# A change to a kernel

A Trainium2 kernel in raw Bass. Each change is traced through the code before it is run; then its result is given, and at the end why.

## The inputs

From the reference program:

~~~python
kernel_name = 'mk_lm_tower_d1_tok_ids512_r4_2c6bba'
~~~

The reference program's inputs, by name, type and shape:

~~~text
x: int32 [8, 256]
L0_tok_emb_2: float32 [25000, 128]
L0_tok_emb_3: float32 [25000, 128]
L0_tok_emb_4: float32 [25000, 128]
L0_tok_proj_w: float32 [128, 384]
L0_tok_proj_b: float32 [128]
L0_attn_w_qkv: float32 [384, 128]
L0_attn_b_qkv: float32 [384]
L0_attn_w_pre: float32 [8, 8]
L0_attn_w_post: float32 [8, 8]
L0_attn_w_out: float32 [128, 128]
L0_attn_b_out: float32 [128]
L0_ffn_gate_w: float32 [64, 128]
L0_ffn_w1: float32 [64, 128, 128]
L0_ffn_w3: float32 [64, 128, 128]
L0_ffn_w2: float32 [64, 128, 128]
L0_ffn_sw1: float32 [128, 352]
L0_ffn_sw3: float32 [128, 352]
L0_ffn_sw2: float32 [352, 128]
~~~

## The kernel

This version passes the check below. Parts that the changes do not touch are left out, as marked.

~~~python
import numpy as np
import concourse.bass as bass
from concourse import mybir
from contextlib import ExitStack
B, S, D = 8, 256, 128
T = B * S
NH, DH = 8, 16
P = 128
NT = T // P
TPS = S // P
VOCAB, NGRAMS = 25000, 3
E, K, IE, IS = 64, 8, 128, 352
CAP = T + P
DUMMY = E * CAP
ROW = D + E + 1
TILES = T * K // P + E
ACCS = 4
RING = 16
PAIRS = RING // 2
GROUPS = TILES // RING
PER_ACC = RING // ACCS
SHC = 512
SHM = [(0, 128), (128, 128), (256, 96)]
BIG = 3.0e38
f32, bf16, i32 = mybir.dt.float32, mybir.dt.bfloat16, mybir.dt.int32
ALU, ACT, AX = mybir.AluOpType, mybir.ActivationFunctionType, mybir.AxisListType
def wait(eng, sem, value):
    if not isinstance(value, int) or value > 0:
        eng.wait_ge(sem, value)
class Count:
    def __init__(self, eng, sem, per, n):
        self.eng, self.sem, self.per, self.base, self.k = eng, sem, per, per * n, 0
    def __call__(self, ins):
        ins.then_inc(self.sem, 1)
        self.k += 1
    def wait(self):
        wait(self.eng, self.sem, self.base + self.k)
    def end(self):
        assert self.k == self.per, (self.k, self.per)
def tower(nc, x, emb2, emb3, emb4, w1, w3, w2, sw1, sw3, sw2, proj_t, qkv_t, out_t, gate_t,
          bias_rows, bias_cols, pre_cols, post_row, rope, consts, iotas, ids, out):
    with ExitStack() as ctx:
        def sb(name, shape, dt=f32):
            return ctx.enter_context(nc.sbuf_tensor(name, shape, dt))
        def sem(name):
            return ctx.enter_context(nc.semaphore(name))
        lists = nc.dram_tensor("lists", [DUMMY + P, ROW], f32).ap()
        acc = [nc.dram_tensor(f"acc{r}", [CAP, D], f32).ap() for r in range(ACCS)]
        w13_sb = sb("w13_sb", [P, E, 2 * IE])
        w2_sb = sb("w2_sb", [P, E, D])
        sw1_sb = sb("sw1_sb", [P, IS])
        sw3_sb = sb("sw3_sb", [P, IS])
        sw2_sb = sb("sw2_sb", [P, 3, D])
        proj_sb = sb("proj_sb", [P, NGRAMS, D])
        qkv_sb = sb("qkv_sb", [P, 5, D])
        outw_sb = sb("outw_sb", [P, D])
# ... lines 57 to 63 left out
        rope_sb = sb("rope_sb", [P, 2, S])
        const_sb = sb("const_sb", [P, 3 * P + E + ROW])
        ident, ones = const_sb[:, 0:P], const_sb[:, P:2 * P]
        before = const_sb[:, 2 * P:3 * P]
        base1 = const_sb[:, 3 * P:3 * P + E]
        pad = const_sb[:, 3 * P + E:3 * P + E + ROW]
        iota_sb = sb("iota_sb", [E, TILES + 16 + E])
        tile_no, tile_lo = iota_sb[:, 0:TILES], iota_sb[:, TILES:TILES + 16]
        upto = iota_sb[:, TILES + 16:TILES + 16 + E]
        ids_sb = sb("ids_sb", [P, NT], i32)
        ones_h = sb("ones_h", [P, P], bf16)
        before_h = sb("before_h", [P, P], bf16)
        xi = sb("xi", [B, S], i32)
        xf = sb("xf", [B, S + 4])
        hash_f = sb("hash_f", [B, NGRAMS, S + 1])
        quo = sb("quo", [B, S + 1], i32)
        quo_f = sb("quo_f", [B, S + 1])
        fix = sb("fix", [B, S + 1])
# ... lines 82 to 96 left out
        vh = sb("vh", [P, 4, TPS, D])
# ... lines 98 to 112 left out
        cum = sb("cum", [P, E], bf16)
        posm = sb("posm", [P, TPS, E])
        pos8 = sb("pos8", [P, TPS, 8])
        pos = sb("pos", [P, 2, TPS, 8], i32)
        cnt = sb("cnt", [E, 1])
        ntiles = sb("ntiles", [E, 1])
        ends = sb("ends", [E, 1])
        gap = sb("gap", [E, 1])
        cmp16 = sb("cmp16", [E, 16])
        past = sb("past", [E, TILES])
        tab_e = sb("tab_e", [1, TILES + 4], i32)
        tab_off = sb("tab_off", [1, TILES], i32)
        offf = sb("offf", [1, TILES])
        tab_pad = sb("tab_pad", [1, E], i32)
        rows = sb("rows", [P, RING, ROW])
        x_t = sb("x_t", [P, 2, 2, P])
        sg = sb("sg", [P, 2, 2, IE])
        hid = sb("hid", [P, 2, 2, IE])
        hid_t = sb("hid_t", [P, 2, 2, P])
        y_sb = xn2_t[:, :].rearrange("p (r d) -> p r d", r=RING)
        sh_g = pr[:, 0, :, :].rearrange("p a s -> p (a s)")
        sh_hid = pr[:, 1:4, :, :].rearrange("p m a s -> p m (a s)")
        acc_in = w13_sb[:, :, :].rearrange("p e n -> p (e n)")[:, 0:ACCS * NT * D] \
            .rearrange("p (r t d) -> p r t d", r=ACCS, t=NT)
        ps = ctx.enter_context(nc.psum_tensor("ps", [P, 8, 512], f32))
        SC, PT, OB, M0, M1, M2 = (0, 1), (2, 3), 4, 5, 6, 7
        L = sem("loaded_x"); LC = sem("loaded_consts"); LW = sem("loaded_experts"); LS = sem("loaded_shared")
        zeroed = sem("accumulators_zeroed")
        setup = sem("setup_done"); hashed = sem("hash_step"); hash_t = sem("hash_transposed"); idx_ok = sem("indices_ready")
        idx_n = sem("indices_of_sequence"); gathered = sem("rows_gathered")
# ... lines 143 to 151 left out
        sent = [sem("rows_sent_even"), sem("rows_sent_odd")]; row_free = sem("row_buffer_free")
        c_mm = sem("counts"); tb = sem("table_step"); padded = sem("padding_written")
        shg = sem("shared_products"); sha = sem("shared_silu"); shh = sem("shared_hidden"); shy = sem("shared_out"); she = sem("shared_added")
        x_ld = [sem(f"pair_loaded{k}") for k in range(PAIRS)]
        x_tr = sem("tile_transposed"); x_ev = sem("tile_evacuated"); h_mm = sem("hidden_product"); h_si = sem("silu_done")
        h_mu = sem("hidden_ready"); h_tr = sem("hidden_transposed"); h_ev = sem("hidden_evacuated"); y_mm = sem("expert_out")
        y_ev = sem("weighted_out"); added = [sem(f"scattered{r}") for r in range(ACCS)]
        acc_ld = sem("accumulators_loaded"); fin = sem("final_step"); stored = sem("stored"); passed = sem("wait_passed")
        block = ctx.enter_context(nc.Block())
        N_SETUP, N_HASH, N_LN1, N_LN2, N_RS, N_TK, N_PS = 5, 20, 7, 8, 12, 11, 7
        def hold(eng, sem_, value):
            if not isinstance(value, int) or value > 0:
                eng.wait_ge(sem_, value)
                eng.sem_inc(passed, 1)
        def front(eng, slot):
            for s in range(NH):
                slot(0, 0, s, True, False)
            with eng.Fori(0, 3) as j:
                for par in (1, 0):
                    for s in range(NH):
                        slot(2 * j + (1 if par else 2), par, s, True, True)
            for s in range(NH):
                slot(B - 1, 1, s, False, True)
        def table(ap, engine, most):
            return nc.values_load_multi_w_load_instructions(
                ap, engines=[engine], min_val=0, max_val=most,
                skip_runtime_bounds_check_because="the tables' entries are clamped where they are made")[1]
        def write_padding(eng, nce, engine, first):
            with nce.Fori(0, 2) as g:
                at = table(tab_pad[0:1, bass.ds(16 * g + first, 16)], engine, DUMMY - P)
                for a in at:
                    eng.dma_start(lists[bass.ds(a, P), :], pad).then_inc(padded, 16)
        @block.sync
        def _(sp):
            sp.dma_start(xi[:, :], x).then_inc(L, 16)
            for dst, src in ((const_sb[:, :], consts), (iota_sb[:, :], iotas), (ids_sb[:, :], ids),
                             (proj_sb[:, :, :], proj_t.rearrange("(g p) d -> p g d", p=P)),
                             (qkv_sb[:, :, :], qkv_t.rearrange("p (a d) -> p a d", a=5)),
                             (brow[:, :, :], bias_rows[0:2].rearrange("(o a) d -> o a d", o=1)), (outb_sb[:, :], bias_rows[2:3].to_broadcast([P, D])), (bcol[:, :], bias_cols),
                             (pre_sb[:, :], pre_cols), (rope_sb[:, :, :], rope.rearrange("a p s -> p a s")),
                             (post_sb[:, :, :], post_row.to_broadcast([P, NH, D])),
                             (outw_sb[:, :], out_t), (gate_sb[:, :], gate_t)):
                sp.dma_start(dst, src).then_inc(LC, 16)
            for dst, src in ((sw1_sb[:, :], sw1), (sw3_sb[:, :], sw3),
                             (sw2_sb[:, 0:2, :], sw2[0:2 * P, :].rearrange("(m p) d -> p m d", p=P)),
                             (sw2_sb[0:IS - 2 * P, 2, :], sw2[2 * P:IS, :])):
                sp.dma_start(dst, src).then_inc(LS, 16)
            sp.wait_ge(LC, 16 * 13)
            for c in range(B):
                sp.wait_ge(gathered, 16 * TPS * NGRAMS * (c + 1))
                e = slice(E // B * c, E // B * (c + 1))
                sp.dma_start(w13_sb[:, e, 0:IE], w1[e].rearrange("e h i -> h e i")).then_inc(LW, 16)
                sp.dma_start(w13_sb[:, e, IE:2 * IE], w3[e].rearrange("e h i -> h e i")).then_inc(LW, 16)
                sp.dma_start(w2_sb[:, e, :], w2[e].rearrange("e i h -> i e h")).then_inc(LW, 16)
                if c >= B - ACCS:
                    sp.dma_start(acc[c - B + ACCS].rearrange("(a p) d -> p a d", p=P),
                                 pad[:, 0:D].rearrange("p (o d) -> p o d", o=1).to_broadcast([P, CAP // P, D])).then_inc(zeroed, 16)
            sp.dma_start(lists[DUMMY:DUMMY + P, :], pad).then_inc(padded, 16)
            sp.wait_ge(tb, 8)
            write_padding(sp, nc.sync, mybir.EngineType.SP, 0)
            sp.wait_ge(padded, 16 * (E + 1))
            for par in range(2):
                sp.wait_ge(sent[par], 16 * TPS * K * (B // 2))
            sp.wait_ge(tb, 12)
            def group(j, first):
                at = table(tab_off[0:1, bass.ds(RING * j, RING)], mybir.EngineType.SP, DUMMY)
                for r in range(RING):
                    if not first:
                        sp.wait_ge(added[r % ACCS], 16 * (PER_ACC * (j - 1) + r // ACCS + 1))
                    sp.dma_start(rows[:, r, :], lists[bass.ds(at[r], P), :]).then_inc(x_ld[r // 2], 16)
            group(0, True)
            with nc.sync.Fori(1, GROUPS) as j:
                group(j, False)
            for r in range(ACCS):
                sp.wait_ge(added[r], 16 * (TILES // ACCS))
                sp.dma_start(acc_in[:, r, :, :], acc[r][0:T, :].rearrange("(t p) d -> p t d", p=P)).then_inc(acc_ld, 16)
            for g in range(4):
                t = slice(4 * g, 4 * g + 4)
                sp.wait_ge(fin, ACCS * (g + 1))
                sp.dma_start(out.rearrange("b (c p) d -> p (b c) d", p=P)[:, t, :], h_all[:, t, :]).then_inc(stored, 16)
            sp.wait_ge(stored, 16 * 4)
        @block.gpsimd
        def _(pool):
            tables = (emb2, emb3, emb4)
            def gather(n):
                hold(pool, idx_n, n + 1)
                if not isinstance(n, int) or n > 0:
                    hold(pool, e_tr, TPS * n)
                for a in range(TPS * NGRAMS):
                    nc.gpsimd.indirect_dma_start(
                        out=emb_g[:, a, :], out_offset=None, in_=tables[a % NGRAMS],
                        in_offset=bass.IndirectOffsetOnAxis(ap=idx_cur[:, a:a + 1], axis=0)).then_inc(gathered, 16)
            def send(n, par):
                hold(pool, ps_s, N_PS * (n + 1))
                for it in range(TPS):
                    for c in range(K):
                        nc.gpsimd.indirect_dma_start(
                            out=lists, out_offset=bass.IndirectOffsetOnAxis(ap=pos[:, par, it, c:c + 1], axis=0),
                            in_=row[:, par, it, :], in_offset=None).then_inc(sent[par], 16)
            def free_rows(m):
                pool.wait_ge(sent[(m - 1) % 2] if isinstance(m, int) else m[0], 16 * TPS * K * ((m - 1) // 2 + 1 if isinstance(m, int) else m[1]))
                pool.sem_inc(row_free, 1)
            pool.sem_inc(row_free, 2)
            gather(0)
            gather(1)
            gather(2)
            gather(3)
            send(0, 0)
            with nc.gpsimd.Fori(0, 2) as j:
                gather(2 * j + 4)
                free_rows((sent[0], j + 1))
                send(2 * j + 1, 1)
                gather(2 * j + 5)
                free_rows((sent[1], j + 1))
                send(2 * j + 2, 0)
            for m in (5, 6, 7):
                free_rows(m)
                send(m, m % 2)
            pool.wait_ge(zeroed, 16 * ACCS)
            def group(j, first):
                for r in range(RING):
                    pool.wait_ge(y_ev, RING * j + r + 1)
                    if not (first and r < ACCS):
                        pool.wait_ge(added[r % ACCS], 16 * (PER_ACC * j + r // ACCS))
                    pool.sem_inc(passed, 1)
                    nc.gpsimd.indirect_dma_start(
                        out=acc[r % ACCS], out_offset=bass.IndirectOffsetOnAxis(ap=rows[:, r, ROW - 1:ROW].bitcast(i32), axis=0),
                        in_=y_sb[:, r, :], in_offset=None, compute_op=ALU.add).then_inc(added[r % ACCS], 16)
            group(0, True)
            with nc.gpsimd.Fori(1, GROUPS) as j:
                group(j, False)
        @block.tensor
        def _(pe):
            mm = nc.tensor.matmul
            def embed_transpose(n):
                wait(pe, gathered, 16 * TPS * NGRAMS * (n + 1))
                wait(pe, k_rp, 3 * n)
                wait(pe, q_rp, 3 * n)
                for it in range(TPS):
                    for g in range(NGRAMS):
                        last = nc.tensor.transpose(ps[:, (M0, M1)[it], g * P:(g + 1) * P], emb_g[:, it * NGRAMS + g, :], ident)
                    last.then_inc(e_tr, 1)
            def project(n):
                wait(pe, e_zero, 3 * (n + 1))
                for it in range(TPS):
                    o = ps[:, M0, it * P:(it + 1) * P]
                    for g in range(NGRAMS):
                        mm(o, lhsT=emb_t[:, g, it * P:(it + 1) * P], rhs=proj_sb[:, g, :], start=(g == 0), stop=False)
                    last = mm(o, lhsT=ones[0:1, :], rhs=brow[0:1, 0, :], start=False, stop=True)
                last.then_inc(e_proj, 1)
            def norm1_transpose(n):
                wait(pe, ln1, N_LN1 * (n + 1))
                for it in range(TPS):
                    last = nc.tensor.transpose(ps[:, M1, it * P:(it + 1) * P], xn[:, it, :], ident)
                last.then_inc(e_xt, 1)
# ... lines 307 to 316 left out
            def make_k(n):
                wait(pe, v_ev, n + 1)
                for a in range(2):
                    last = mm(ps[:, M0, a * S:(a + 1) * S], lhsT=qkv_sb[:, 2 + a, :], rhs=xn_t[:, :], start=True, stop=True)
                last.then_inc(k_mm, 1)
            def scores(b, par, h):
                wait(pe, q_sc, NH * b + h + 1)
                if h == 0:
                    wait(pe, k_rp, 3 * (b + 1))
                wait(pe, exd, 2 * (NH * b + h - 1))
                for it in range(TPS):
                    last = mm(ps[:, SC[h % 2], it * S:(it + 1) * S], lhsT=qh[:, h % 2, it * P:(it + 1) * P],
                              rhs=k_sb[:, par, :], start=True, stop=True)
                last.then_inc(sc_mm, 1)
            def probs_transpose(u, h):
                wait(pe, nrm, 2 * (u + 1))
                wait(pe, nra, u + 1)
                wait(pe, p_ev, u - 1)
                for jt in range(2):
                    for it in range(TPS):
                        last = nc.tensor.transpose(ps[:, PT[h % 2], jt * S + it * P:jt * S + (it + 1) * P],
                                                   pr[:, h % 4, it, jt * P:(jt + 1) * P], ident)
                last.then_inc(p_tr, 1)
# ... lines 340 to 348 left out
            def out_project(n):
                wait(pe, o_ev, n + 1)
                wait(pe, ps_s, N_PS * n)
                for it in range(TPS):
                    last = mm(ps[:, M2, it * P:(it + 1) * P], lhsT=o_t[:, it * P:(it + 1) * P], rhs=outw_sb[:, :],
                              start=True, stop=True)
                last.then_inc(o_mm, 1)
            def norm2_transpose(n, par):
                wait(pe, ln2, N_LN2 * (n + 1))
                for it in range(TPS):
                    last = nc.tensor.transpose(ps[:, M2, it * P:(it + 1) * P], row[:, par, it, 0:D], ident)
                last.then_inc(r_xt, 1)
            def gate(n):
                wait(pe, r_xe, n + 1)
                for it in range(TPS):
                    last = mm(ps[:, M2, it * E:(it + 1) * E], lhsT=xn2_cur[:, it * P:(it + 1) * P], rhs=gate_sb[:, :],
                              start=True, stop=True)
                last.then_inc(g_mm, 1)
            def rank(n):
                wait(pe, tk, N_TK * n + 5)
                wait(pe, g_ex, TPS * (n + 1))
                for it in range(TPS):
                    o = ps[:, M2, 128 + it * E:128 + (it + 1) * E]
                    mm(o, lhsT=before_h[:, :], rhs=mask[:, it, :], start=True, stop=False)
                    if it:
                        mm(o, lhsT=ones_h[:, :], rhs=mask[:, 0, :], start=False, stop=False)
                    last = mm(o, lhsT=ones_h[:, :], rhs=cum[:, :], start=False, stop=True)
                last.then_inc(rk_mm, 1)
            pe.wait_ge(LC, 16 * 13)
            pe.wait_ge(hashed, N_HASH)
            for it in range(TPS):
                for g in range(NGRAMS):
# ... lines 381 to 383 left out
            last.then_inc(hash_t, 1)
            pe.wait_ge(setup, N_SETUP)
            embed_transpose(0)
            project(0)
# ... lines 388 to 416 left out
            U = NH * B
# ... lines 418 to 421 left out
            values(U - 1, B - 1, 7)
            out_project(B - 1)
            norm2_transpose(B - 1, 1)
            gate(B - 1)
            rank(B - 1)
            pe.wait_ge(ps_s, N_PS * B)
            mm(ps[0:E, M0, 0:1], lhsT=cum[:, :], rhs=ones_h[:, 0:1], start=True, stop=True)
            mm(ps[0:1, M1, 0:E], lhsT=ones_h[:, 0:1], rhs=cum[:, :], start=True, stop=True).then_inc(c_mm, 1)
            pe.wait_ge(tb, 4)
            mm(ps[0:E, M2, 0:1], lhsT=upto, rhs=ntiles[:, :], start=True, stop=True).then_inc(c_mm, 1)
            pe.wait_ge(tb, 9)
            mm(ps[0:1, M0, 0:TILES], lhsT=ones[0:E, 0:1], rhs=past[:, :], start=True, stop=True)
            mm(ps[0:1, M1, 0:TILES], lhsT=gap[:, :], rhs=past[:, :], start=True, stop=True).then_inc(c_mm, 1)
            pe.wait_ge(LS, 16 * 4)
            pe.wait_ge(r_xe, B)
            def shared(c):
                for m, (lo, w) in enumerate(SHM):
                    k = 3 * c + m
                    wait(pe, shh, k - 1)
                    for a, wt in enumerate((sw1_sb, sw3_sb)):
                        last = mm(ps[0:w, 2 * (m % 2) + a, :], lhsT=wt[:, lo:lo + w], rhs=xn2_t[:, bass.ds(c * SHC, SHC)],
                                  start=True, stop=True)
                    last.then_inc(shg, 1)
                    if m == 1:
                        wait(pe, shh, k)
                wait(pe, shh, 3 * c + 3)
                wait(pe, she, c)
                for t in range(SHC // P):
                    for m, (lo, w) in enumerate(SHM):
                        last = mm(ps[:, OB, t * P:(t + 1) * P], lhsT=sh_hid[0:w, m, t * P:(t + 1) * P], rhs=sw2_sb[0:w, m, :],
                                  start=(m == 0), stop=(m == 2))
                last.then_inc(shy, 1)
            for c in range(T // SHC):
                shared(c)
            pe.wait_ge(she, T // SHC)
            pe.wait_ge(LW, 16 * 24)
            pe.wait_ge(tb, 12)
            def tile_transpose(q, k, j):
                wait(pe, x_ld[k], 32 * (j + 1))
                wait(pe, x_ev, q - 1)
                for t in range(2):
                    last = nc.tensor.transpose(ps[:, k % 2, t * P:(t + 1) * P], rows[:, 2 * k + t, 0:D], ident)
                last.then_inc(x_tr, 1)
            def hidden(q, k, e):
                wait(pe, x_ev, q + 1)
                wait(pe, h_mu, q - 1)
                for t in range(2):
                    last = mm(ps[:, 2 + k % 2, t * 2 * IE:(t + 1) * 2 * IE], lhsT=x_t[:, k % 2, t, :],
                              rhs=w13_sb[:, bass.ds(e[t], 1), :].rearrange("p a n -> p (a n)"), start=True, stop=True)
                last.then_inc(h_mm, 1)
            def hidden_transpose(q, k):
                wait(pe, h_mu, q + 1)
                wait(pe, h_ev, q - 1)
                for t in range(2):
                    last = nc.tensor.transpose(ps[:, 4 + k % 2, t * P:(t + 1) * P], hid[:, k % 2, t, :], ident)
                last.then_inc(h_tr, 1)
            def down(q, k, e):
                wait(pe, h_ev, q + 1)
                wait(pe, y_ev, 2 * (q - 1))
                for t in range(2):
                    last = mm(ps[:, 6 + k % 2, t * D:(t + 1) * D], lhsT=hid_t[:, k % 2, t, :],
                              rhs=w2_sb[:, bass.ds(e[t], 1), :].rearrange("p a n -> p (a n)"), start=True, stop=True)
                last.then_inc(y_mm, 1)
            def group(j, first, last):
                q = PAIRS * j
                n = RING + (2 if last else 4)
                e = table(tab_e[0:1, bass.ds(RING * j, n)], mybir.EngineType.PE, E - 1)
                if first:
                    tile_transpose(0, 0, 0)
                    tile_transpose(1, 1, 0)
                    hidden(0, 0, e[2:4])
                for k in range(PAIRS):
                    if not (last and k >= PAIRS - 2):
                        tile_transpose(q + k + 2, (k + 2) % PAIRS, j + (k + 2) // PAIRS)
                    if not (last and k == PAIRS - 1):
                        hidden(q + k + 1, (k + 1) % PAIRS, e[2 * k + 4:2 * k + 6])
                    hidden_transpose(q + k, k)
                    if not (first and k == 0):
                        down(q + k - 1, (k - 1) % PAIRS, e[2 * k:2 * k + 2])
                if last:
                    down(q + PAIRS - 1, PAIRS - 1, e[RING:RING + 2])
# ... lines 503 to 507 left out
        def _(act):
            copy = ACT.Copy
            def embed_evac(n):
                for it in range(TPS):
                    wait(act, e_tr, TPS * n + it + 1)
                    if it == 0:
                        wait(act, e_proj, n)
                    nc.scalar.activation(emb_t[:, :, it * P:(it + 1) * P],
                                         ps[:, (M0, M1)[it], 0:NGRAMS * P].rearrange("p (g t) -> p g t", g=NGRAMS), copy).then_inc(e_ev, 1)
            def norm1_evac(n):
                wait(act, e_xt, n + 1)
                wait(act, k_mm, n)
                nc.scalar.activation(xn_t[:, :], ps[:, M1, 0:S], copy).then_inc(e_xe, 1)
            def exps(u, h):
                wait(act, mx, u + 1)
                wait(act, p_tr, u - 3)
                for it in range(TPS):
                    nc.scalar.activation(pr[:, h % 4, it, :], ps[:, SC[h % 2], it * S:(it + 1) * S], ACT.Exp,
                                         bias=neg_max[:, h % 4, it:it + 1], scale=-1.0,
                                         accum_out=total[:, h % 4, it:it + 1]).then_inc(exd, 1)
            def scale_q(b, par, h):
                u = NH * b + h
                if h == 0:
                    wait(act, q_rp, 3 * (b + 1))
                wait(act, sc_mm, u - 1)
                nc.scalar.activation(qh[:, h % 2, :], q_sb[:, par, :], copy, scale=npre[:, h:h + 1]).then_inc(q_sc, 1)
            def normalise_half(u, h):
                wait(act, nrm, 2 * u + 1)
                nc.scalar.activation(pr[:, h % 4, 1, :], pr[:, h % 4, 1, :], copy, scale=inv[:, h % 4, 1:2]).then_inc(nra, 1)
            def probs_evac(u, h):
                wait(act, p_tr, u + 1)
                wait(act, pv, u - 1)
                nc.scalar.activation(pr_t[:, h % 2, :], ps[:, PT[h % 2], :], copy).then_inc(p_ev, 1)
            def attended_evac(n):
                wait(act, pv, NH * (n + 1))
                nc.scalar.activation(o_t[:, :], ps[:, OB, 0:S], copy).then_inc(o_ev, 1)
            def norm2_evac(n):
                wait(act, r_xt, n + 1)
                nc.scalar.activation(xn2_t[:, bass.ds(n * S, S)], ps[:, M2, 0:S], copy)
                nc.scalar.activation(xn2_cur[:, :], ps[:, M2, 0:S], copy).then_inc(r_xe, 1)
            def gate_exps(n):
                wait(act, tk, N_TK * n + 6)
                for it in range(TPS):
                    nc.scalar.activation(ex[:, it, :], ps[:, M2, it * E:(it + 1) * E], ACT.Exp,
                                         bias=ntop[:, it:it + 1], scale=1.0).then_inc(g_ex, 1)
            embed_evac(0)
            norm1_evac(0)
            act.wait_ge(setup, N_SETUP)
            scale_q(0, 0, 0)
            def slot(b, par, s, embeds, routes):
# ... lines 558 to 578 left out
            U = NH * B
            normalise_half(U - 1, 7)
            probs_evac(U - 2, 6)
            probs_evac(U - 1, 7)
            attended_evac(B - 1)
            norm2_evac(B - 1)
            gate_exps(B - 1)
            act.wait_ge(tb, 8)
            write_padding(act, nc.scalar, mybir.EngineType.Activation, E // 2)
            for c in range(T // SHC):
                for m, (lo, w) in enumerate(SHM):
                    wait(act, shg, 3 * c + m + 1)
                    wait(act, shh, 3 * c + m)
                    nc.scalar.activation(sh_g[0:w, :], ps[0:w, 2 * (m % 2), :], ACT.Silu).then_inc(sha, 1)
            def silu(q, k):
                wait(act, h_mm, q + 1)
                wait(act, h_mu, q - 1)
                nc.scalar.activation(sg[:, k % 2, :, :], ps[:, 2 + k % 2, :].rearrange("p (t a n) -> p t a n", t=2, a=2)[:, :, 0, :],
                                     ACT.Silu).then_inc(h_si, 1)
            def hid_evac(q, k):
                wait(act, h_tr, q + 1)
                wait(act, y_mm, q - 1)
                nc.scalar.activation(hid_t[:, k % 2, :, :].rearrange("p t n -> p (t n)"), ps[:, 4 + k % 2, 0:2 * P], copy).then_inc(h_ev, 1)
            def group(j, last):
                for k in range(PAIRS):
                    if not (last and k == PAIRS - 1):
                        silu(PAIRS * j + k + 1, (k + 1) % PAIRS)
                    hid_evac(PAIRS * j + k, k)
# ... lines 607 to 612 left out
        def _(dve):
            v = nc.vector
            def rsqrt(n, first, last):
                st = Count(dve, rs, N_RS, n)
                c = slice(first, last)
# ... lines 618 to 632 left out
            def indices(n):
                if not isinstance(n, int) or n > 0:
                    wait(dve, gathered, 16 * TPS * NGRAMS * n)
                    v.tensor_scalar(idx_cur[:, :], idx_all[:, bass.ds(n, 1), :].rearrange("p o a -> p (o a)"), 0, None, ALU.add).then_inc(idx_n, 1)
                else:
                    v.tensor_copy(idx_cur[:, :], idx_all[:, 0, :]).then_inc(idx_n, 1)
            def edges(n):
                wait(dve, e_ev, TPS * (n + 1))
                v.memset(emb_t[:, 0:3, 0:1], 0.0).then_inc(e_zero, 1)
                v.memset(emb_t[:, 1:3, S - 1:S], 0.0).then_inc(e_zero, 1)
                v.memset(emb_t[:, 2:3, 1:2], 0.0).then_inc(e_zero, 1)
# ... lines 644 to 655 left out
            def scale1(n):
                st = Count(dve, ln1, N_LN1, n)
                st.k = 5
                wait(dve, e_xt, n)
                for it in range(TPS):
                    st(v.tensor_scalar(xn[:, it, :], ps[:, M0, it * D:(it + 1) * D], mv[:, it, 0:1], nt[:, 1, it:it + 1], ALU.subtract, ALU.mult))
                st.end()
            def evac_v(n, par):
                wait(dve, v_mm, n + 1)
                v.tensor_scalar(v_sb[:, par, :, :].rearrange("p t d -> p (t d)"), ps[:, M0, 0:TPS * D], 0.0, None, ALU.add).then_inc(v_ev, 1)
            def rotate(n, par, src_sem, sem_, bank, dst, col):
                st = Count(dve, sem_, 3, n)
# ... lines 668 to 680 left out
            def scale_v(u, par, h):
                wait(dve, pv, u - 3)
                v.tensor_tensor(vh[:, h % 4, :, :], v_sb[:, par, :, :],
                                post_sb[:, h:h + 1, :].to_broadcast([P, TPS, D]), ALU.mult).then_inc(v_sc, 1)
            def maxima(u, h):
                wait(dve, sc_mm, u + 1)
                wait(dve, exd, 2 * (u - 3))
                v.tensor_reduce(neg_max[:, h % 4, :], ps[:, SC[h % 2], :].rearrange("p (t s) -> p t s", t=TPS), AX.X, ALU.min).then_inc(mx, 1)
            def normalise(u, h):
                wait(dve, exd, 2 * (u + 1))
                v.reciprocal(inv[:, h % 4, :], total[:, h % 4, :]).then_inc(nrm, 1)
                wait(dve, nrm, 2 * u + 1)
                v.tensor_scalar(pr[:, h % 4, 0, :], pr[:, h % 4, 0, :], inv[:, h % 4, 0:1], None, ALU.mult).then_inc(nrm, 1)
            def moments2(n):
                st = Count(dve, ln2, N_LN2, n)
# ... lines 696 to 727 left out
            def weigh(n, par):
                st = Count(dve, tk, N_TK, n)
                st.k = 6
                wait(dve, g_ex, TPS * (n + 1))
                for it in range(TPS):
                    st(v.scalar_tensor_tensor(out=ex[:, it, :], in0=ex[:, it, :], scalar=1.0, in1=mask[:, it, :], op0=ALU.mult, op1=ALU.mult,
                                              accum_out=wsum[:, 0, it:it + 1]))
                st.wait()
                st(v.reciprocal(wsum[:, 1, :], wsum[:, 0, :]))
                st.wait()
                for it in range(TPS):
                    st(v.tensor_scalar(row[:, par, it, D:D + E], ex[:, it, :], wsum[:, 1, it:it + 1], None, ALU.mult))
                st.end()
            def place(n, par):
                st = Count(dve, ps_s, N_PS, n)
                rk = ps[:, M2, 128:128 + TPS * E].rearrange("p (t e) -> p t e", t=TPS)
                wait(dve, rk_mm, n + 1)
                st(v.tensor_tensor(posm[:, :, :], rk, base1.rearrange("p (o e) -> p o e", o=1).to_broadcast([P, TPS, E]), ALU.add))
                st(v.tensor_tensor(cum[:, :], cum[:, :], mask[:, 0, :], ALU.add))
                st.wait()
                st(v.tensor_tensor(posm[:, :, :], posm[:, :, :], mask[:, :, :], ALU.mult))
                st(v.tensor_tensor(cum[:, :], cum[:, :], mask[:, 1, :], ALU.add))
                hold(dve, ps_s, st.base + st.k)
                for it in range(TPS):
                    st(v.max(pos8[:, it, :], posm[:, it, :]))
                st.wait()
                st(v.tensor_scalar(pos[:, par, :, :], pos8[:, :, :], -1.0, None, ALU.add))
                st.end()
            hs = [0]
            def link(ins):
                hs[0] += 1
                ins.then_inc(hashed, 1)
                dve.wait_ge(hashed, hs[0])
            link(v.memset(xf[:, :], 0.0))
            dve.wait_ge(L, 16)
            link(v.tensor_copy(xf[:, 2:2 + S], xi[:, :]))
            W = S + 1
            link(v.scalar_tensor_tensor(out=hash_f[:, 0, :], in0=xf[:, 0:W], scalar=64.0, in1=xf[:, 1:1 + W], op0=ALU.mult, op1=ALU.add))
            link(v.scalar_tensor_tensor(out=hash_f[:, 1, :], in0=hash_f[:, 0, :], scalar=64.0, in1=xf[:, 2:2 + W], op0=ALU.mult, op1=ALU.add))
            def modulo(a):
                link(v.tensor_scalar(quo[:, :], a, 1.0 / VOCAB, None, ALU.mult))
                link(v.tensor_copy(quo_f[:, :], quo[:, :]))
                link(v.scalar_tensor_tensor(out=a, in0=quo_f[:, :], scalar=-float(VOCAB), in1=a, op0=ALU.mult, op1=ALU.add))
                link(v.tensor_scalar(fix[:, :], a, 0.0, float(VOCAB), ALU.is_lt, ALU.mult))
                link(v.tensor_tensor(a, a, fix[:, :], ALU.add))
                link(v.tensor_scalar(fix[:, :], a, float(VOCAB), -float(VOCAB), ALU.is_ge, ALU.mult))
                link(v.tensor_tensor(a, a, fix[:, :], ALU.add))
# ... lines 775 to 778 left out
            dve.wait_ge(hash_t, 1)
            v.tensor_copy(idx_all[:, 0:B, :].rearrange("p b a -> p (b a)"), ps[:, M2, 0:B * TPS * NGRAMS]).then_inc(idx_ok, 1)
            v.memset(idx_all[:, B, :], 0).then_inc(idx_ok, 1)
            dve.wait_ge(idx_ok, 2)
            indices(0)
            dve.wait_ge(LC, 16 * 13)
            v.tensor_scalar(npre[:, :], pre_sb[:, :], -float(DH) ** -0.5, None, ALU.mult).then_inc(setup, 1)
            v.tensor_copy(ones_h[:, :], ones).then_inc(setup, 1)
            v.tensor_copy(before_h[:, :], before).then_inc(setup, 1)
            v.memset(cum[:, :], 0.0).then_inc(setup, 1)
            v.memset(tab_e[:, :], 0).then_inc(setup, 1)
            dve.wait_ge(setup, N_SETUP)
            edges(0)
            indices(1)
            moments1(0)
            rsqrt(0, 0, TPS)
            scale1(0)
            evac_v(0, 0)
            rotate(0, 0, q_mm, q_rp, M1, q_sb, 0)
            rotate(0, 0, k_mm, k_rp, M0, k_sb, 2)
            def slot(b, par, s, embeds, routes):
# ... lines 800 to 828 left out
            U = NH * B
# ... lines 830 to 832 left out
            rsqrt(B + 1, TPS, 2 * TPS)
            scale2(B - 1, 1)
            choose(B - 1)
            weigh(B - 1, 1)
            place(B - 1, 1)
            tk_ = [0]
            def step(ins):
                tk_[0] += 1
                ins.then_inc(tb, 1)
                dve.wait_ge(tb, tk_[0])
            dve.wait_ge(c_mm, 1)
            step(v.tensor_copy(cnt[:, :], ps[0:E, M0, 0:1]))
            step(v.tensor_tensor(offf[0:1, 0:E], ps[0:1, M1, 0:E], base1[0:1, :], ALU.add))
            step(v.tensor_scalar(cmp16[:, :], tile_lo, cnt[:, 0:1], None, ALU.is_lt))
            step(v.tensor_reduce(ntiles[:, :], cmp16[:, :], AX.X, ALU.add))
            step(v.tensor_scalar(gap[:, :], ntiles[:, :], -float(P), float(CAP), ALU.mult, ALU.add))
            step(v.tensor_scalar(tab_pad[:, :], offf[0:1, 0:E], -1.0, None, ALU.add))
            dve.wait_ge(c_mm, 2)
            step(v.tensor_copy(ends[:, :], ps[0:E, M2, 0:1]))
            step(v.memset(cmp16[:, 0:1], 0.0))
            step(v.tensor_scalar(past[:, :], tile_no, ends[:, 0:1], None, ALU.is_ge))
            dve.wait_ge(c_mm, 3)
            step(v.scalar_tensor_tensor(out=offf[:, :], in0=tile_no[0:1, :], scalar=float(P), in1=ps[0:1, M1, 0:TILES], op0=ALU.mult, op1=ALU.add))
            step(v.tensor_scalar(tab_off[:, :], offf[:, :], float(DUMMY), None, ALU.min))
            step(v.tensor_scalar(tab_e[:, 2:2 + TILES], ps[0:1, M0, 0:TILES], float(E - 1), None, ALU.min))
            for c in range(T // SHC):
                for m, (lo, w) in enumerate(SHM):
                    wait(dve, sha, 3 * c + m + 1)
                    wait(dve, shy, c)
                    v.tensor_tensor(sh_hid[0:w, m, :], sh_g[0:w, :], ps[0:w, 2 * (m % 2) + 1, :], ALU.mult).then_inc(shh, 1)
                wait(dve, shy, c + 1)
                hc = h_all[:, c * (SHC // P):(c + 1) * (SHC // P), :].rearrange("p t d -> p (t d)")
                v.tensor_tensor(hc, ps[:, OB, :], hc, ALU.add).then_inc(she, 1)
            def tile_evac(q, k):
                wait(dve, x_tr, q + 1)
                wait(dve, h_mm, q - 1)
                v.tensor_copy(x_t[:, k % 2, :, :].rearrange("p t n -> p (t n)"), ps[:, k % 2, 0:2 * P]).then_inc(x_ev, 1)
            def gated(q, k):
                wait(dve, h_si, q + 1)
                wait(dve, h_tr, q - 1)
                v.tensor_tensor(hid[:, k % 2, :, :], sg[:, k % 2, :, :],
                                ps[:, 2 + k % 2, :].rearrange("p (t a n) -> p t a n", t=2, a=2)[:, :, 1, :], ALU.mult).then_inc(h_mu, 1)
            def weighted(q, k, e):
                wait(dve, y_mm, q + 1)
                for t in range(2):
                    v.tensor_scalar(y_sb[:, 2 * k + t, :], ps[:, 6 + k % 2, t * D:(t + 1) * D],
                                    rows[:, 2 * k + t, bass.ds(e[t] + D, 1)], None, ALU.mult).then_inc(y_ev, 1)
            def group(j, first, last):
                q = PAIRS * j
                e = table(tab_e[0:1, bass.ds(RING * j, RING + (2 if last else 0))], mybir.EngineType.DVE, E - 1)
                if first:
                    tile_evac(0, 0)
                    tile_evac(1, 1)
                    gated(0, 0)
                for k in range(PAIRS):
                    if not (last and k >= PAIRS - 2):
                        tile_evac(q + k + 2, (k + 2) % PAIRS)
                    if not (last and k == PAIRS - 1):
                        gated(q + k + 1, (k + 1) % PAIRS)
                    if not (first and k == 0):
                        weighted(q + k - 1, (k - 1) % PAIRS, e[2 * k:2 * k + 2])
                if last:
                    weighted(q + PAIRS - 1, PAIRS - 1, e[RING:RING + 2])
            group(0, True, False)
            with nc.vector.Fori(1, GROUPS - 1) as j:
                group(j, False, False)
            group(GROUPS - 1, False, True)
            dve.wait_ge(acc_ld, 16 * ACCS)
            for g in range(4):
                t = slice(4 * g, 4 * g + 4)
                for r in range(ACCS):
                    if r:
                        dve.wait_ge(fin, ACCS * g + r)
                    v.tensor_tensor(h_all[:, t, :], h_all[:, t, :], acc_in[:, r, t, :], ALU.add).then_inc(fin, 1)
_OUT = (B, S, D)
def kernel(**inputs):
# ... lines 909 to 921 left out
    rope = np.stack([np.tile(np.cos(ang).reshape(DH, S), (NH, 1)),
                     np.tile((sign * np.sin(ang)).reshape(DH, S), (NH, 1))]).astype(f)
    p = np.arange(P)
    padding = np.zeros((P, ROW), f)
    padding[:, ROW - 1] = (T + p).astype(np.int32).view(f)
    consts = np.concatenate([np.eye(P, dtype=f), np.ones((P, P), f), (p[:, None] < p[None, :]).astype(f),
                             np.tile((np.arange(E) * CAP + 1).astype(f), (P, 1)), padding], axis=1)
    e = np.arange(E)
    iotas = np.concatenate([np.tile(np.arange(TILES, dtype=f), (E, 1)), np.tile(P * np.arange(16, dtype=f), (E, 1)),
                            (e[:, None] <= e[None, :]).astype(f)], axis=1)
    args = {
        "x": g["x"], "emb2": g["L0_tok_emb_2"], "emb3": g["L0_tok_emb_3"], "emb4": g["L0_tok_emb_4"],
        "w1": g["L0_ffn_w1"], "w3": g["L0_ffn_w3"], "w2": g["L0_ffn_w2"],
        "sw1": g["L0_ffn_sw1"], "sw3": g["L0_ffn_sw3"], "sw2": g["L0_ffn_sw2"],
        "proj_t": g["L0_tok_proj_w"].T,
        "qkv_t": np.concatenate([wq.T, wq[swap].T, wk.T, wk[swap].T, wv.T], axis=1),
        "out_t": g["L0_attn_w_out"].T, "gate_t": g["L0_ffn_gate_w"].T,
        "bias_rows": np.stack([g["L0_tok_proj_b"], bv, g["L0_attn_b_out"]]),
# ... lines 940 to 947 left out
    for name, a in args.items():
        a = np.ascontiguousarray(a)
        arrays[f"in_{name}"] = a
        aps.append(nc.dram_tensor(f"in_{name}", a.shape, mybir.dt.from_np(a.dtype), kind="ExternalInput").ap())
    aps.append(nc.dram_tensor("out_0", _OUT, f32, kind="ExternalOutput").ap())
# ... lines 953 to 956 left out
~~~

## The check

Each version is built for the chip and then run in the instruction-level simulator with its race detector on. The run must end, and the outputs must be finite and agree with the reference within bounds. A version can fail by a data race, a semaphore race, a deadlock, NaN or inf, wrong values, a read of memory that it has not written, or a refusal by the build. The simulator fills memory that was never written with NaN and refuses most reads of bytes that still belong to an earlier tile. The race detector takes semaphore waits and drains, with what follows from them, as order. Queue order serves between TensorE's matmuls and transposes, except in the row-tile case below; on another engine it does not order a compute instruction's write after an earlier compute instruction's read, whatever the distance. It also counts as data races, when nothing orders them, two engines on one PSUM bank and 32-partition quadrant, reads included; two matmuls from different row tiles of one tiling mode into one bank and quadrant; and two Pool instructions in which different Q7 cores both read or both write the same 16 partitions, the cores being counted from each operand's start partition. A wait on an engine's compute instruction covers its earlier compute instructions. Most reads of SBUF or PSUM bytes last written under another tensor's name are refused, padding included.

## Change 1, to the kernel above

~~~diff
--- before.py
+++ after.py
@@ -10,8 +10,9 @@
 TPS = S // P
 VOCAB, NGRAMS = 25000, 3
 E, K, IE, IS = 64, 8, 128, 352
-CAP = T + P
+CAP = T
 DUMMY = E * CAP
+ACC = T + P
 ROW = D + E + 1
 TILES = T * K // P + E
 ACCS = 4
@@ -45,7 +46,7 @@
         def sem(name):
             return ctx.enter_context(nc.semaphore(name))
         lists = nc.dram_tensor("lists", [DUMMY + P, ROW], f32).ap()
-        acc = [nc.dram_tensor(f"acc{r}", [CAP, D], f32).ap() for r in range(ACCS)]
+        acc = [nc.dram_tensor(f"acc{r}", [ACC, D], f32).ap() for r in range(ACCS)]
         w13_sb = sb("w13_sb", [P, E, 2 * IE])
         w2_sb = sb("w2_sb", [P, E, D])
         sw1_sb = sb("sw1_sb", [P, IS])
@@ -67,9 +68,10 @@
         before = const_sb[:, 2 * P:3 * P]
         base1 = const_sb[:, 3 * P:3 * P + E]
         pad = const_sb[:, 3 * P + E:3 * P + E + ROW]
-        iota_sb = sb("iota_sb", [E, TILES + 16 + E])
+        iota_sb = sb("iota_sb", [E, TILES + 16 + E + 1])
         tile_no, tile_lo = iota_sb[:, 0:TILES], iota_sb[:, TILES:TILES + 16]
         upto = iota_sb[:, TILES + 16:TILES + 16 + E]
+        list_base = iota_sb[:, TILES + 16 + E:TILES + 16 + E + 1]
         ids_sb = sb("ids_sb", [P, NT], i32)
         ones_h = sb("ones_h", [P, P], bf16)
         before_h = sb("before_h", [P, P], bf16)
@@ -120,15 +122,19 @@
         gap = sb("gap", [E, 1])
         cmp16 = sb("cmp16", [E, 16])
         past = sb("past", [E, TILES])
+        begun = sb("begun", [E, TILES])
+        last_at = sb("last_at", [E, 1])
         tab_e = sb("tab_e", [1, TILES + 4], i32)
         tab_off = sb("tab_off", [1, TILES], i32)
         offf = sb("offf", [1, TILES])
-        tab_pad = sb("tab_pad", [1, E], i32)
+        lastf = sb("lastf", [1, TILES])
+        doubled = sb("doubled", [1, TILES])
+        row_no = sb("row_no", [P, 1])
+        fresh = sb("fresh", [P, TILES])
         rows = sb("rows", [P, RING, ROW])
         x_t = sb("x_t", [P, 2, 2, P])
-        sg = sb("sg", [P, 2, 2, IE])
-        hid = sb("hid", [P, 2, 2, IE])
         hid_t = sb("hid_t", [P, 2, 2, P])
+        sg, hid = (vh[:, 2 * a:2 * a + 2, :, :] for a in range(2))
         y_sb = xn2_t[:, :].rearrange("p (r d) -> p r d", r=RING)
         sh_g = pr[:, 0, :, :].rearrange("p a s -> p (a s)")
         sh_hid = pr[:, 1:4, :, :].rearrange("p m a s -> p m (a s)")
@@ -158,7 +164,7 @@
         y_ev = sem("weighted_out"); added = [sem(f"scattered{r}") for r in range(ACCS)]
         acc_ld = sem("accumulators_loaded"); fin = sem("final_step"); stored = sem("stored"); passed = sem("wait_passed")
         block = ctx.enter_context(nc.Block())
-        N_SETUP, N_HASH, N_LN1, N_LN2, N_RS, N_TK, N_PS = 5, 20, 7, 8, 12, 11, 7
+        N_SETUP, N_HASH, N_LN1, N_LN2, N_RS, N_TK, N_PS = 6, 20, 7, 8, 12, 11, 7
         def hold(eng, sem_, value):
             if not isinstance(value, int) or value > 0:
                 eng.wait_ge(sem_, value)
@@ -176,11 +182,6 @@
             return nc.values_load_multi_w_load_instructions(
                 ap, engines=[engine], min_val=0, max_val=most,
                 skip_runtime_bounds_check_because="the tables' entries are clamped where they are made")[1]
-        def write_padding(eng, nce, engine, first):
-            with nce.Fori(0, 2) as g:
-                at = table(tab_pad[0:1, bass.ds(16 * g + first, 16)], engine, DUMMY - P)
-                for a in at:
-                    eng.dma_start(lists[bass.ds(a, P), :], pad).then_inc(padded, 16)
         @block.sync
         def _(sp):
             sp.dma_start(xi[:, :], x).then_inc(L, 16)
@@ -197,6 +198,11 @@
                              (sw2_sb[0:IS - 2 * P, 2, :], sw2[2 * P:IS, :])):
                 sp.dma_start(dst, src).then_inc(LS, 16)
             sp.wait_ge(LC, 16 * 13)
+            sp.wait_ge(gathered, 16 * TPS * NGRAMS)
+            for c in range(4):
+                sp.dma_start(lists[0:DUMMY, :].rearrange("(e r) c -> r e c", e=E)[0:P, E // 4 * c:E // 4 * (c + 1), :],
+                             pad.rearrange("p (o c) -> p o c", o=1).to_broadcast([P, E // 4, ROW])).then_inc(padded, 16)
+            sp.dma_start(lists[DUMMY:DUMMY + P, :], pad).then_inc(padded, 16)
             for c in range(B):
                 sp.wait_ge(gathered, 16 * TPS * NGRAMS * (c + 1))
                 e = slice(E // B * c, E // B * (c + 1))
@@ -205,14 +211,10 @@
                 sp.dma_start(w2_sb[:, e, :], w2[e].rearrange("e i h -> i e h")).then_inc(LW, 16)
                 if c >= B - ACCS:
                     sp.dma_start(acc[c - B + ACCS].rearrange("(a p) d -> p a d", p=P),
-                                 pad[:, 0:D].rearrange("p (o d) -> p o d", o=1).to_broadcast([P, CAP // P, D])).then_inc(zeroed, 16)
-            sp.dma_start(lists[DUMMY:DUMMY + P, :], pad).then_inc(padded, 16)
-            sp.wait_ge(tb, 8)
-            write_padding(sp, nc.sync, mybir.EngineType.SP, 0)
-            sp.wait_ge(padded, 16 * (E + 1))
+                                 pad[:, 0:D].rearrange("p (o d) -> p o d", o=1).to_broadcast([P, ACC // P, D])).then_inc(zeroed, 16)
             for par in range(2):
                 sp.wait_ge(sent[par], 16 * TPS * K * (B // 2))
-            sp.wait_ge(tb, 12)
+            sp.wait_ge(tb, 14)
             def group(j, first):
                 at = table(tab_off[0:1, bass.ds(RING * j, RING)], mybir.EngineType.SP, DUMMY)
                 for r in range(RING):
@@ -256,6 +258,7 @@
             gather(1)
             gather(2)
             gather(3)
+            pool.wait_ge(padded, 16 * 5)
             send(0, 0)
             with nc.gpsimd.Fori(0, 2) as j:
                 gather(2 * j + 4)
@@ -425,13 +428,15 @@
             gate(B - 1)
             rank(B - 1)
             pe.wait_ge(ps_s, N_PS * B)
-            mm(ps[0:E, M0, 0:1], lhsT=cum[:, :], rhs=ones_h[:, 0:1], start=True, stop=True)
-            mm(ps[0:1, M1, 0:E], lhsT=ones_h[:, 0:1], rhs=cum[:, :], start=True, stop=True).then_inc(c_mm, 1)
-            pe.wait_ge(tb, 4)
-            mm(ps[0:E, M2, 0:1], lhsT=upto, rhs=ntiles[:, :], start=True, stop=True).then_inc(c_mm, 1)
-            pe.wait_ge(tb, 9)
+            mm(ps[0:E, M0, 0:1], lhsT=cum[:, :], rhs=ones_h[:, 0:1], start=True, stop=True).then_inc(c_mm, 1)
+            pe.wait_ge(tb, 3)
+            mm(ps[0:E, M1, 0:1], lhsT=upto, rhs=ntiles[:, :], start=True, stop=True).then_inc(c_mm, 1)
+            pe.wait_ge(tb, 10)
             mm(ps[0:1, M0, 0:TILES], lhsT=ones[0:E, 0:1], rhs=past[:, :], start=True, stop=True)
-            mm(ps[0:1, M1, 0:TILES], lhsT=gap[:, :], rhs=past[:, :], start=True, stop=True).then_inc(c_mm, 1)
+            mm(ps[0:1, M1, 0:TILES], lhsT=gap[:, :], rhs=past[:, :], start=True, stop=True)
+            mm(ps[0:1, M2, 0:TILES], lhsT=last_at[:, :], rhs=begun[:, :], start=True, stop=True).then_inc(c_mm, 1)
+            pe.wait_ge(tb, 16)
+            mm(ps[:, M0, 0:TILES], lhsT=ones[0:1, :], rhs=doubled[:, :], start=True, stop=True).then_inc(c_mm, 1)
             pe.wait_ge(LS, 16 * 4)
             pe.wait_ge(r_xe, B)
             def shared(c):
@@ -455,7 +460,7 @@
                 shared(c)
             pe.wait_ge(she, T // SHC)
             pe.wait_ge(LW, 16 * 24)
-            pe.wait_ge(tb, 12)
+            pe.wait_ge(tb, 17)
             def tile_transpose(q, k, j):
                 wait(pe, x_ld[k], 32 * (j + 1))
                 wait(pe, x_ev, q - 1)
@@ -583,8 +588,6 @@
             attended_evac(B - 1)
             norm2_evac(B - 1)
             gate_exps(B - 1)
-            act.wait_ge(tb, 8)
-            write_padding(act, nc.scalar, mybir.EngineType.Activation, E // 2)
             for c in range(T // SHC):
                 for m, (lo, w) in enumerate(SHM):
                     wait(act, shg, 3 * c + m + 1)
@@ -787,6 +790,7 @@
             v.tensor_copy(before_h[:, :], before).then_inc(setup, 1)
             v.memset(cum[:, :], 0.0).then_inc(setup, 1)
             v.memset(tab_e[:, :], 0).then_inc(setup, 1)
+            v.tensor_copy(row_no[:, :], ids_sb[:, 0:1]).then_inc(setup, 1)
             dve.wait_ge(setup, N_SETUP)
             edges(0)
             indices(1)
@@ -836,25 +840,32 @@
             weigh(B - 1, 1)
             place(B - 1, 1)
             tk_ = [0]
-            def step(ins):
+            def step(ins, last=True):
                 tk_[0] += 1
                 ins.then_inc(tb, 1)
-                dve.wait_ge(tb, tk_[0])
+                if last:
+                    dve.wait_ge(tb, tk_[0])
             dve.wait_ge(c_mm, 1)
             step(v.tensor_copy(cnt[:, :], ps[0:E, M0, 0:1]))
-            step(v.tensor_tensor(offf[0:1, 0:E], ps[0:1, M1, 0:E], base1[0:1, :], ALU.add))
             step(v.tensor_scalar(cmp16[:, :], tile_lo, cnt[:, 0:1], None, ALU.is_lt))
             step(v.tensor_reduce(ntiles[:, :], cmp16[:, :], AX.X, ALU.add))
-            step(v.tensor_scalar(gap[:, :], ntiles[:, :], -float(P), float(CAP), ALU.mult, ALU.add))
-            step(v.tensor_scalar(tab_pad[:, :], offf[0:1, 0:E], -1.0, None, ALU.add))
+            step(v.tensor_scalar(gap[:, :], ntiles[:, :], -float(P), float(CAP), ALU.mult, ALU.add), False)
+            step(v.tensor_scalar(last_at[:, :], cnt[:, :], float(P), list_base, ALU.max, ALU.add), False)
             dve.wait_ge(c_mm, 2)
-            step(v.tensor_copy(ends[:, :], ps[0:E, M2, 0:1]))
-            step(v.memset(cmp16[:, 0:1], 0.0))
-            step(v.tensor_scalar(past[:, :], tile_no, ends[:, 0:1], None, ALU.is_ge))
+            step(v.tensor_copy(ends[:, :], ps[0:E, M1, 0:1]))
+            step(v.tensor_tensor(cnt[:, :], ends[:, :], ntiles[:, :], ALU.subtract))
+            step(v.tensor_scalar(past[:, :], tile_no, ends[:, 0:1], None, ALU.is_ge), False)
+            step(v.tensor_scalar(begun[:, :], tile_no, cnt[:, 0:1], None, ALU.is_ge))
+            step(v.tensor_tensor(begun[:, :], begun[:, :], past[:, :], ALU.subtract))
             dve.wait_ge(c_mm, 3)
             step(v.scalar_tensor_tensor(out=offf[:, :], in0=tile_no[0:1, :], scalar=float(P), in1=ps[0:1, M1, 0:TILES], op0=ALU.mult, op1=ALU.add))
-            step(v.tensor_scalar(tab_off[:, :], offf[:, :], float(DUMMY), None, ALU.min))
-            step(v.tensor_scalar(tab_e[:, 2:2 + TILES], ps[0:1, M0, 0:TILES], float(E - 1), None, ALU.min))
+            step(v.tensor_scalar(offf[:, :], offf[:, :], float(DUMMY), None, ALU.min))
+            step(v.scalar_tensor_tensor(out=lastf[:, :], in0=ps[0:1, M2, 0:TILES], scalar=float(DUMMY), in1=offf[:, :], op0=ALU.add, op1=ALU.min))
+            step(v.tensor_copy(tab_off[:, :], lastf[:, :]), False)
+            step(v.tensor_tensor(doubled[:, :], offf[:, :], lastf[:, :], ALU.subtract), False)
+            step(v.tensor_scalar(tab_e[:, 2:2 + TILES], ps[0:1, M0, 0:TILES], float(E - 1), None, ALU.min), False)
+            dve.wait_ge(c_mm, 4)
+            step(v.tensor_scalar(fresh[:, :], ps[:, M0, 0:TILES], row_no[:, 0:1], None, ALU.is_le))
             for c in range(T // SHC):
                 for m, (lo, w) in enumerate(SHM):
                     wait(dve, sha, 3 * c + m + 1)
@@ -872,11 +883,12 @@
                 wait(dve, h_tr, q - 1)
                 v.tensor_tensor(hid[:, k % 2, :, :], sg[:, k % 2, :, :],
                                 ps[:, 2 + k % 2, :].rearrange("p (t a n) -> p t a n", t=2, a=2)[:, :, 1, :], ALU.mult).then_inc(h_mu, 1)
-            def weighted(q, k, e):
+            def weighted(q, k, e, tile):
                 wait(dve, y_mm, q + 1)
                 for t in range(2):
                     v.tensor_scalar(y_sb[:, 2 * k + t, :], ps[:, 6 + k % 2, t * D:(t + 1) * D],
-                                    rows[:, 2 * k + t, bass.ds(e[t] + D, 1)], None, ALU.mult).then_inc(y_ev, 1)
+                                    rows[:, 2 * k + t, bass.ds(e[t] + D, 1)],
+                                    fresh[:, bass.ds(tile + t, 1)], ALU.mult, ALU.mult).then_inc(y_ev, 1)
             def group(j, first, last):
                 q = PAIRS * j
                 e = table(tab_e[0:1, bass.ds(RING * j, RING + (2 if last else 0))], mybir.EngineType.DVE, E - 1)
@@ -890,9 +902,9 @@
                     if not (last and k == PAIRS - 1):
                         gated(q + k + 1, (k + 1) % PAIRS)
                     if not (first and k == 0):
-                        weighted(q + k - 1, (k - 1) % PAIRS, e[2 * k:2 * k + 2])
+                        weighted(q + k - 1, (k - 1) % PAIRS, e[2 * k:2 * k + 2], RING * j + 2 * (k - 1))
                 if last:
-                    weighted(q + PAIRS - 1, PAIRS - 1, e[RING:RING + 2])
+                    weighted(q + PAIRS - 1, PAIRS - 1, e[RING:RING + 2], RING * j + RING - 2)
             group(0, True, False)
             with nc.vector.Fori(1, GROUPS - 1) as j:
                 group(j, False, False)
@@ -928,7 +940,7 @@
                              np.tile((np.arange(E) * CAP + 1).astype(f), (P, 1)), padding], axis=1)
     e = np.arange(E)
     iotas = np.concatenate([np.tile(np.arange(TILES, dtype=f), (E, 1)), np.tile(P * np.arange(16, dtype=f), (E, 1)),
-                            (e[:, None] <= e[None, :]).astype(f)], axis=1)
+                            (e[:, None] <= e[None, :]).astype(f), (e * CAP - DUMMY - P)[:, None].astype(f)], axis=1)
     args = {
         "x": g["x"], "emb2": g["L0_tok_emb_2"], "emb3": g["L0_tok_emb_3"], "emb4": g["L0_tok_emb_4"],
         "w1": g["L0_ffn_w1"], "w3": g["L0_ffn_w3"], "w2": g["L0_ffn_w2"],
~~~

### Trace

**1. Inventory, in diff order.**
- `CAP = T` (2048), so `DUMMY` = 131072; new `ACC` = 2176. This touches `lists`, `acc`, `base1` and `gap`.
- `acc` gets `ACC` rows.
- `iota_sb` gains one column, `list_base`.
- New SBUF: `begun`, `last_at`, `lastf`, `doubled`, `row_no`, `fresh`. `tab_pad` goes. `sg` and `hid` become views of `vh`.
- `N_SETUP` = 6. `write_padding` is removed from SP and ACT.
- SP pads 128 rows per list early, plus the dummy rows, on `padded`. Its old `tb`/`padded` waits go, and `tb` 12 becomes 14.
- Pool waits `padded` 80 before `send(0, 0)`.
- PE: count products reordered over M0, M1, M2 (banks 5, 6, 7); `c_mm` reaches 4; waits on `tb` 3, 10, 16, 17.
- ACT: its `tb` wait is removed.
- DVE: `row_no` copy, 17 steps with some waits dropped, `weighted` with a second pointer scalar.
- Host: `iotas` gains a column.

**2. List geometry.** An expert holds at most T = 2048 rows, and its list is exactly 2048, so no list reaches the next one. Expert 63 ends at 131072 = `DUMMY`. `base1` = e*2048+1 follows `CAP` on the host. Positions stay below 2^24, exact in fp32. Padding indices T+p reach 2175, within `acc`'s 2176 rows; the zeroing DMA uses `ACC // P` = 17. Consistent.

**3. Early padding.** The destination view is `"(e r) c -> r e c"` with r = 2048, cut to `[0:P, 16c:16c+16, :]`, shape [128,16,193]. The source is `pad` as [128,1,193] broadcast to [128,16,193]. Shapes match, the SBUF partition is dim 0, and only the source repeats. Four of these plus the dummy write give 5*16 = 80. The highest padded list row is 63*2048+127, below `DUMMY`, so the writes are disjoint. `pad` is loaded, since SP waits `LC`.

Can a padding write land on top of a sent row? `pool.wait_ge(padded, 16 * 5)` precedes the first `send`, and 80 is the full total, so every byte has landed.

Is there a cycle? SP needs only `gathered` 96, which is `gather(0)`; Pool reaches its new wait after `gather(3)`, which needs `idx_n` and `e_tr`, neither fed by `send`. No cycle appears in the printed lines.

**4. Removed `padded` wait on SP.** SP's reads of `lists` now rest on `sent[par]` reaching 16*2*8*4 = 1024 for both parities. Those DMAs were issued by Pool after its `padded` wait, so the padding is ordered before the reads by transitivity. `padded` has one issuer and one wait at its total.

**5. Setup count.** The increments are `npre`, `ones_h`, `before_h`, `cum`, `tab_e`, `row_no`: six. `row_no` copies `ids_sb[:, 0:1]`, i32 to fp32, after `LC` 208. The host array `ids` is in the omitted lines; it should hold p in column 0, as the token numbering by P implies, but that line is not visible.

**6. Step numbering.** cnt 1, cmp16 2, ntiles 3, gap 4, last_at 5, ends 6, cnt(start) 7, past 8, begun 9, begun-past 10, offf 11, offf min 12, lastf 13, tab_off 14, doubled 15, tab_e 16, fresh 17.
- PE `tb` 3: `ntiles` is ready.
- PE `tb` 10: `gap`, `last_at`, `past` and `begun` are all complete.
- SP `tb` 14: `tab_off` is ready.
- PE `tb` 16: `doubled` is ready and the M0 read by `tab_e` is over.
- PE `tb` 17: all of it.

**7. Dropped waits.** Step 7 overwrites `cnt`, which step 5 reads without its own wait. Is that write ordered? Step 6 ends with `tb` 6, which covers 4 and 5, before step 7 starts. Step 10 reads `past` from step 8; step 9's wait on 9 covers it. Step 12 rewrites `offf` after the wait on 11. Steps 14, 15, 16 only read waited values and write separate tensors. Step 17 waits `c_mm` 4, and its input `row_no` is covered by the setup wait.

**8. PSUM.** First product into M0 after `ps_s`; step 1 reads it. The next M0 write comes after `tb` 10. M1 is written after `tb` 3, read at step 6, and rewritten after 10. M2's earlier readers are ACT's `norm2_evac` and `gate_exps` (both through `g_ex`) and the DVE's own work before `ps_s` 56. Steps 11, 13, 16 read banks 6, 7, 5 while PE waits on `tb` 16. The broadcast product then writes M0 and step 17 reads it; meanwhile `shared` uses banks 0 to 4. `hidden_transpose` touches bank 5 only after `tb` 17. All row tiles start at partition 0. Step 13 has one PSUM input and one SBUF input, which is legal.

**9. Arithmetic by hand.** Take expert e, cnt = 300: `ntiles` 3, `last_at` = 300+2048e-131072-128. Tiles in [start, ends) have `begun` 1, so M2 + `DUMMY` = 2048e+172. `offf` is 2048e + 0, 128, 256; the minimum gives 0, 128, 172; `doubled` is 0, 0, 84. Rows 84..127 of the last tile are list rows 256..299, and rows 0..83 repeat 172..255. `is_le` gives 1 where doubled <= p, so each row counts once.

For cnt = 40, max gives 128, offset 2048e, and rows 40..127 come from padding. For cnt = 0, start = ends, so `begun` is 0. cnt = 128 and 2048 give doubled 0. Unused tiles get M2 = 0, offset `DUMMY`, weight zero. Each tile's indices are distinct tokens or distinct T+p, so no scatter repeats an index. The repeated rows add zero. The values are fp32 integers with at most one nonzero product, so they should be exact.

**10. `weighted`.** At k = 0 the pair is PAIRS*j-1, tile RING*j-2; for j = 1 this is 14, and e[0:2] at table position 16 is tile 14 through the shift of 2. The final call takes RING*11+14 = 190, with t = 1 reaching 191, the last column of `fresh`. Both pointer scalars are fp32, so they have the same dtype, as the Trainium skill's vector-engine page requires of two scalars in one instruction. Extra register expressions on DVE are small; nothing printed shows a limit.

**11. `sg`/`hid` in `vh`.** `vh` is [P,4,2,128]; the halves are [P,2,2,128], the old shapes, under the one name `vh`. Could `silu(0)` overwrite `vh` while attention still reads it? It waits `h_mm` 1, a PE product issued after all attention products and after `tb` 17, and matmuls complete in order. `gated` comes after `h_si`. Both halves are written before their reads.

**12. ACT without `tb` 8.** Its first write to `sh_g` waits `shg` 1, which PE raises after `tb` 16, so the former order is still implied.

**13. Space and host.** 4096 bytes of `sg`/`hid` and 256 of `tab_pad` leave; about 3.1 KiB arrive. Usage falls. The `iotas` width 192+16+64+1 matches `iota_sb`. `last_at` takes an immediate and an fp32 [E,1] scalar, both legal.

**14. Weighing.** No fault was found. The riskiest new access is the scatter into rows padded beforehand, closed by `pool.wait_ge(padded, 16 * 5)`; next is the `vh` reuse, closed by the `h_mm` wait. What remains is the unseen `ids` contents and the builder's register handling. The forecast is a pass.

Verdict before the run: it passes the check (chance of passing: 86 in 100).

### Result

The version passed the check.

## Why change 1 passed

A near version failed with a data race:

~~~text
PsumBankConflict: PSUM bank conflict (core 0): PE WRITE(ps) and the earlier DVE READ(ps) both use PSUM bank 5, partitions 0-31, and nothing orders them: the earlier instruction is DVE instruction #773 and engine PE is only synchronized with DVE instructions through #772.
Prior Instruction I-5133 : DVE TensorScalarPtr out=[dt.int32@tab_e_set+2:[[196, 1], [1, 192]]] in=[dt.float32@ps_set+2560:[[4096, 1], [1, 192]], 63] op0=AluOpType.min reverse0=False op1=AluOpType.bypass reverse1=False apply_transpose=False is_tensor_scalar_addr=False is_scalar_tensor_tensor=False is_tensor_tensor_scan=False negate_second_output=False  update:S[table_step]++1
[cut]
~~~

From that version to this one:

~~~diff
--- before.py
+++ after.py
@@ -436,5 +436,5 @@
             mm(ps[0:1, M1, 0:TILES], lhsT=gap[:, :], rhs=past[:, :], start=True, stop=True)
             mm(ps[0:1, M2, 0:TILES], lhsT=last_at[:, :], rhs=begun[:, :], start=True, stop=True).then_inc(c_mm, 1)
-            pe.wait_ge(tb, 15)
+            pe.wait_ge(tb, 16)
             mm(ps[:, M0, 0:TILES], lhsT=ones[0:1, :], rhs=doubled[:, :], start=True, stop=True).then_inc(c_mm, 1)
             pe.wait_ge(LS, 16 * 4)
~~~

The easiest place to break is PSUM bank 5 (M0). DVE step 16 reads it with `step(v.tensor_scalar(tab_e[:, 2:2 + TILES], ps[0:1, M0, 0:TILES], ...), False)`, and the fourth `c_mm` product then overwrites it. That product's data input, `doubled`, is ready at `tb` 15, so a wait sized by data alone would be one short. The line `pe.wait_ge(tb, 16)` also covers the `tab_e` read.

The near version had 15 there. Its message names the pair: a PE write against DVE instruction #773, the `tab_e` read at `ps_set+2560` in bank 5, partitions 0-31, with PE synchronized only through #772. The increments count to `doubled` 15 and `tab_e` 16, which matches.

The deciding rule, that two engines on one bank and 32-partition quadrant need an order, comes from the check, the message and the Trainium skill's PSUM page. DVE waits for `c_mm` 4 only after issuing that read, so nothing there held PE back.

Elsewhere, `pool.wait_ge(padded, 16 * 5)` keeps the early padding ahead of every `send`, and PE's wait on `tb` 10 covers the last of `past`, `begun` and `last_at`. The simulator pass does not show how a chip behaves; that is not run.

The trace in hindsight. The forecast was right. Step 8, with step 6's count, decided it: the M0 read by `tab_e` is over at `tb` 16.

Two details are false. Step 9, "at most one nonzero product": true of `last_at` with `begun`, but the sums over `past` can have up to 64 nonzero terms; they stay exact as integers of modest size. Step 13, "about 3.1 KiB arrive": four [.,192] buffers give 3072 bytes, three single columns 12, so 3084 bytes, about 3.0 KiB; usage still falls.

Step 5 rested on the left-out `ids` array. The pass settles for the simulator the doubts about its column 0 and the builder's register handling.

To carry over. When per-step waits are dropped and a PSUM bank is reused, size the writer's semaphore wait by the last other-engine read of that bank as well as by the operand it needs, recounting the increments one by one.
